# Gated triangle multiplication, then gated row mixing with layer norm

A Trainium2 kernel in Tile, and a series of changes to it. Each change is traced through the code, then its result is given.

The first phase loads `x` in chunks of 16 rows. VectorE takes `bn_stats` and `bn_aggr`, GpSimd turns the variance into `rs`, TensorE transposes and multiplies by `wz`, and gated products gather in `lr` before a store to the DRAM tile `lr_d`. The second phase reads `lr_d` one channel at a time, forms a product over `kb` in PSUM and stores it to `core_d`. The third phase calls `tick` once per row and four times more, with up to five rows in flight as `r0` to `r4`, and stores four finished rows at a time. Tiles rotate through the `bufs` slots of their tags, and the waits between engines come from tracked reads and writes of each tile.

## The inputs

The reference program's inputs, by name, type and shape:

~~~text
x: float32 [1, 384, 384, 128]
L0_conv_norm_g: float32 [128]
L0_conv_norm_b: float32 [128]
L0_conv_Wl: float32 [128, 128]
L0_conv_bl: float32 [128]
L0_conv_Wlg: float32 [128, 128]
L0_conv_blg: float32 [128]
L0_conv_Wr: float32 [128, 128]
L0_conv_br: float32 [128]
L0_conv_Wrg: float32 [128, 128]
L0_conv_brg: float32 [128]
L0_conv_onorm_g: float32 [128]
L0_conv_onorm_b: float32 [128]
L0_conv_Wout: float32 [128, 128]
L0_conv_bout: float32 [128]
L0_conv_Wg: float32 [128, 128]
L0_conv_bg: float32 [128]
L1_conv_W_left: float32 [128, 128]
L1_conv_b_left: float32 [128]
L1_conv_W_right: float32 [128, 128]
L1_conv_b_right: float32 [128]
L1_conv_W_gate: float32 [128, 128]
L1_conv_b_gate: float32 [128]
L1_conv_W_eq: float32 [128, 128]
L1_conv_b_eq: float32 [128]
L1_conv_W_out: float32 [128, 128]
L1_conv_b_out: float32 [128]
L1_conv_ln_scale: float32 [128]
L1_conv_ln_bias: float32 [128]
~~~

## The kernel

This version passes the check below.

~~~python
from contextlib import ExitStack
import concourse.bass as bass
import concourse.tile as tile
from concourse import mybir
from concourse.masks import make_identity
from concourse._compat import with_exitstack
F32 = mybir.dt.float32
AF = mybir.ActivationFunctionType
ALU = mybir.AluOpType
PSUM = bass.MemoryType.PSUM
DRAM = bass.MemoryType.DRAM
P = 128
EPS = 1e-5
@with_exitstack
def triangle_then_gated_row_kernel(ctx: ExitStack, tc: tile.TileContext, a: dict, out: bass.AP):
    nc = tc.nc
    x = a["x"].rearrange("b i j c -> (b i) j c")
    y = out.rearrange("b i j c -> (b i) j c")
    N, _, C = x.shape
    H = a["L0_conv_Wl"].shape[1]
    assert C == P and H == P and N % P == 0
    NB = N // P
    G = 64
    NG = N // G
    XR = 16
    RG = 4
    cpool = ctx.enter_context(tc.tile_pool(name="const", bufs=1))
    dpool = ctx.enter_context(tc.tile_pool(name="scratch", bufs=1, space=DRAM))
    lr_d = dpool.tile([H, N, N, 2], F32, name="lr_d")
    core_d = dpool.tile([N, H, N], F32, name="core_d")
    def const(shape, name):
        return cpool.tile(shape, F32, tag=name, name=name)
    def load(dst, src):
        nc.sync.dma_start(out=dst, in_=src)
    def column(name):
        t = const([P, 1], "col_" + name)
        load(t, a[name].rearrange("(p o) -> p o", o=1))
        return t
    def matrix(name):
        t = const([P, P], "mat_" + name)
        load(t, a[name])
        return t
    ident = const([P, P], "ident")
    make_identity(nc, ident)
    avg = const([P, P], "avg")
    nc.vector.memset(avg, 1.0 / P)
    mhalf = const([P, XR], "mhalf")
    nc.vector.memset(mhalf, -0.5)
    wcat = const([P, 4 * H], "wcat")
    bcat = const([1, 4 * H], "bcat")
    for n, (w, b) in enumerate((("Wl", "bl"), ("Wr", "br"), ("Wlg", "blg"), ("Wrg", "brg"))):
        load(wcat[:, n * H:(n + 1) * H], a["L0_conv_" + w])
        load(bcat[:, n * H:(n + 1) * H], a["L0_conv_" + b].rearrange("(o h) -> o h", o=1))
    g0, b0 = column("L0_conv_norm_g"), column("L0_conv_norm_b")
    go, bo = column("L0_conv_onorm_g"), column("L0_conv_onorm_b")
    wout0, bout0 = matrix("L0_conv_Wout"), column("L0_conv_bout")
    wg0, bg0 = matrix("L0_conv_Wg"), column("L0_conv_bg")
    wleft, bleft = matrix("L1_conv_W_left"), column("L1_conv_b_left")
    weq, beq = matrix("L1_conv_W_eq"), column("L1_conv_b_eq")
    wright, bright = matrix("L1_conv_W_right"), column("L1_conv_b_right")
    wgate, bgate = matrix("L1_conv_W_gate"), column("L1_conv_b_gate")
    wout1, bout1 = matrix("L1_conv_W_out"), column("L1_conv_b_out")
    lns, lnb = const([P, C], "lns"), const([P, C], "lnb")
    load(lns, a["L1_conv_ln_scale"].partition_broadcast(P))
    load(lnb, a["L1_conv_ln_bias"].partition_broadcast(P))
    wz = const([P, 4 * H], "wz")
    wc = const([P, C], "wc")
    bz = const([P, 1], "bz")
    with tc.tile_pool(name="prep", bufs=1) as pp, tc.tile_pool(name="prep_ps", bufs=1, space=PSUM) as ps:
        d = pp.tile([P, 1], F32, name="d")
        nc.vector.tensor_sub(d, b0, g0)
        m1 = pp.tile([P, P], F32, name="m1")
        nc.vector.tensor_scalar(m1, avg, d, None, ALU.mult)
        p1 = ps.tile([P, 4 * H], F32, name="p1")
        nc.tensor.matmul(p1, lhsT=m1, rhs=wcat, start=True, stop=False)
        nc.tensor.matmul(p1, lhsT=avg[0:1, :], rhs=bcat, start=False, stop=True)
        nc.vector.scalar_tensor_tensor(wz, wcat, g0, p1, ALU.mult, ALU.add)
        m2 = pp.tile([P, P], F32, name="m2")
        nc.vector.tensor_scalar(m2, avg, go, -1.0, ALU.mult, ALU.mult)
        p2 = ps.tile([P, C], F32, name="p2")
        nc.tensor.matmul(p2, lhsT=m2, rhs=wout0, start=True, stop=True)
        nc.vector.scalar_tensor_tensor(wc, wout0, go, p2, ALU.mult, ALU.add)
        p3 = ps.tile([P, 1], F32, name="p3")
        nc.tensor.matmul(p3, lhsT=wout0, rhs=bo, start=True, stop=True)
        nc.vector.tensor_add(bz, p3, bout0)
        nc.vector.tensor_add(wleft, wleft, weq)
        nc.vector.tensor_add(bleft, bleft, beq)
        nc.vector.tensor_scalar(bright, bright, float(N), None, ALU.mult)
    with tc.tile_pool(name="p1x", bufs=3) as xp, tc.tile_pool(name="p1lr", bufs=2) as lrp, \
         tc.tile_pool(name="p1w", bufs=3) as wp, \
         tc.tile_pool(name="p1t", bufs=2, space=PSUM) as tps, \
         tc.tile_pool(name="p1p", bufs=3, space=PSUM) as pps:
        chunks = [(ig, kb, c) for ig in range(NG) for kb in range(NB) for c in range(G // XR)]
        NQ = XR // 4
        loaded, normed = {}, {}
        def load_chunk(n):
            if n < len(chunks):
                ig, kb, c = chunks[n]
                i0 = ig * G + c * XR
                xt = xp.tile([P, XR, C], F32, tag="xt", name="xt")
                load(xt, x[i0:i0 + XR, kb * P:(kb + 1) * P, :].rearrange("i k c -> k i c"))
                loaded[n] = xt
        lr = {}
        def stats(n, q):
            if q == 0:
                normed[n] = [wp.tile(s, F32, tag=t, name=t) for t, s in
                             (("st", [P, XR, 6]), ("mv", [P, XR, 2]), ("rs", [P, XR]))]
            st, mv, rs = normed[n]
            for r in range(4 * q, 4 * q + 4):
                nc.vector.bn_stats(st[:, r, :], loaded[n][:, r, :])
                nc.vector.bn_aggr(mv[:, r, :], st[:, r, :])
            if q == NQ - 1:
                nc.gpsimd.tensor_scalar(rs, mv[:, :, 1], EPS, 1.0, ALU.add, ALU.mult)
                nc.gpsimd.tensor_tensor(rs, rs, mhalf[:, :XR], ALU.pow)
        def front(n, q):
            xt, (_, mv, rs) = loaded[n], normed[n]
            z = wp.tile([P, 4, C], F32, tag="z", name="z")
            pt = tps.tile([P, 4, P], F32, tag="pt", name="pt")
            for r in range(4):
                rr = 4 * q + r
                nc.vector.tensor_scalar(
                    z[:, r, :], xt[:, rr, :], mv[:, rr, 0:1], rs[:, rr:rr + 1], ALU.subtract, ALU.mult
                )
                nc.tensor.transpose(pt[:, r, :], z[:, r, :], ident)
            zt = wp.tile([P, 4, P], F32, tag="zt", name="zt")
            nc.scalar.activation(zt, pt, AF.Identity, bias=1.0)
            return zt
        def back(n, q, zt):
            ig, kb, c = chunks[n]
            if c == 0 and q == 0:
                lr[ig, kb] = lrp.tile([P, H, G, 2], F32, tag="lr", name="lr")
            t = lr[ig, kb]
            for h2 in range(2):
                pr = pps.tile([P, 2, 4 * H], F32, tag="pr", name="pr")
                for r in range(2):
                    nc.tensor.matmul(pr[:, r, :], lhsT=zt[:, 2 * h2 + r, :], rhs=wz, start=True, stop=True)
                sg = wp.tile([P, 2, 2 * H], F32, tag="sg", name="sg")
                nc.scalar.activation(sg, pr[:, :, 2 * H:], AF.Sigmoid)
                i0 = c * XR + 4 * q + 2 * h2
                nc.vector.tensor_tensor(
                    t[:, :, i0:i0 + 2, :].rearrange("k h i s -> k i s h"),
                    pr[:, :, :2 * H].rearrange("k i (s h) -> k i s h", s=2),
                    sg.rearrange("k i (s h) -> k i s h", s=2),
                    ALU.mult,
                )
            if c == G // XR - 1 and q == NQ - 1:
                nc.sync.dma_start(
                    out=lr_d[:, kb * P:(kb + 1) * P, ig * G:(ig + 1) * G, :].rearrange("h k i s -> k h (i s)"),
                    in_=lr.pop((ig, kb)).rearrange("k h i s -> k h (i s)"),
                )
        for n in range(3):
            load_chunk(n)
        steps = [(n, q) for n in range(len(chunks)) for q in range(NQ)]
        for k in range(NQ + 1):
            stats(*steps[k])
        zt = front(*steps[0])
        for k, (n, q) in enumerate(steps):
            ahead = front(*steps[k + 1]) if k + 1 < len(steps) else None
            back(n, q, zt)
            if k + NQ + 1 < len(steps):
                stats(*steps[k + NQ + 1])
            zt = ahead
            if q == NQ - 1:
                del loaded[n], normed[n]
                load_chunk(n + 3)
    with tc.tile_pool(name="p2in", bufs=4) as inp, tc.tile_pool(name="p2out", bufs=3) as op, \
         tc.tile_pool(name="p2ps", bufs=2, space=PSUM) as ps:
        loaded = {}
        def load_h(h):
            if h < H:
                t = inp.tile([P, NB, N, 2], F32, tag="lrh", name="lrh")
                load(t.rearrange("p b i s -> p b (i s)"), lr_d[h].rearrange("(b p) i s -> p b (i s)", p=P))
                loaded[h] = t
        for h in range(3):
            load_h(h)
        for h in range(H):
            load_h(h + 3)
            t = loaded.pop(h)
            pc = ps.tile([P, NB, 512], F32, tag="pc", name="pc")
            ct = op.tile([P, NB, N], F32, tag="ct", name="ct")
            for ib in range(NB):
                for kb in range(NB):
                    nc.tensor.matmul(
                        pc[:, ib, :N], lhsT=t[:, kb, ib * P:(ib + 1) * P, 0], rhs=t[:, kb, :, 1],
                        start=(kb == 0), stop=(kb == NB - 1),
                    )
                if ib % 2 == 0:
                    nc.vector.tensor_copy(ct[:, ib, :], pc[:, ib, :N])
                else:
                    nc.scalar.copy(ct[:, ib, :], pc[:, ib, :N])
            nc.sync.dma_start(out=core_d[:, h, :].rearrange("(b p) j -> p b j", p=P), in_=ct)
    with tc.tile_pool(name="p3in", bufs=3) as inp, tc.tile_pool(name="p3out", bufs=3) as op, \
         tc.tile_pool(name="p3w", bufs=3) as wp, tc.tile_pool(name="p3s", bufs=4) as sp, \
         tc.tile_pool(name="p3ps", bufs=4, space=PSUM) as ps, \
         tc.tile_pool(name="p3ps2", bufs=2, space=PSUM) as ps2:
        def bank(name):
            return ps.tile([P, 512], F32, tag="bank", name=name)
        def work(name):
            return wp.tile([P, N], F32, tag=name, name=name)
        cols = [slice(b * P, (b + 1) * P) for b in range(NB)]
        loaded, rows = {}, {}
        yts = {}
        def load_rows(i0):
            if i0 < N:
                xt = inp.tile([P, RG, NB, C], F32, tag="xt", name="xt")
                load(xt, x[i0:i0 + RG].rearrange("i (b p) c -> p i b c", p=P))
                ct = inp.tile([P, RG, N], F32, tag="ct", name="ct")
                load(ct, core_d[i0:i0 + RG].rearrange("i h j -> h i j"))
                loaded[i0] = xt, ct
        def block_stats(mv, src):
            st = sp.tile([P, NB, 6], F32, tag="st", name="st")
            for b in range(NB):
                nc.vector.bn_stats(st[:, b, :], src[:, cols[b]])
                nc.vector.bn_aggr(mv[:, b, :], st[:, b, :])
        def tick(t):
            r0, r1, r2, r3, r4 = (rows.get(t - d) for d in range(5))
            mv = sp.tile([P, 2, NB, 2], F32, tag="mv", name="mv")
            rs = sp.tile([P, 2, NB], F32, tag="rs", name="rs")
            if r1:
                pg = bank("pg")
                nc.tensor.matmul(pg[:, :N], lhsT=wg0, rhs=r1["xT"], start=True, stop=True)
                gT = work("gT")
                nc.scalar.activation(gT, pg[:, :N], AF.Sigmoid, bias=bg0)
            if r3:
                py = ps2.tile([P, 512], F32, tag="py", name="py")
                for s in cols:
                    nc.tensor.matmul(py[:, s], lhsT=r3["u"][:, s], rhs=r3["wo"], start=True, stop=False)
                    nc.tensor.matmul(
                        py[:, s], lhsT=r3["res"][:, s], rhs=ident, start=False, stop=True, is_transpose=True
                    )
                block_stats(mv[:, 1], py)
                r3.update(py=py, mv=mv, rs=rs)
            if r2:
                pl, pg2 = bank("pl"), bank("pg2")
                nc.tensor.matmul(pl[:, N:N + 1], lhsT=wright, rhs=r2["tot"], start=True, stop=True)
                nc.tensor.matmul(pg2[:, :N], lhsT=wgate, rhs=r2["x1T"], start=True, stop=True)
                nc.tensor.matmul(pl[:, :N], lhsT=wleft, rhs=r2["x1T"], start=True, stop=True)
                g2 = work("g2")
                nc.scalar.activation(g2, pg2[:, :N], AF.Sigmoid, bias=bgate)
                rsum = sp.tile([P, 1], F32, tag="rsum", name="rsum")
                nc.vector.tensor_add(rsum, pl[:, N:N + 1], bright)
                wo = wp.tile([P, C], F32, tag="wo", name="wo")
                nc.gpsimd.tensor_scalar(wo, wout1, rsum, 1.0, ALU.mult, ALU.mult)
                res = work("res")
                nc.vector.tensor_scalar(res, r2["x1T"], bout1, None, ALU.add)
                u = work("u")
                nc.vector.scalar_tensor_tensor(u, pl[:, :N], bleft, g2, ALU.add, ALU.mult)
                r2.update(u=u, wo=wo, res=res)
            if r0:
                pxt, pcn = bank("pxt"), bank("pcn")
                pr = ps2.tile([P, 512], F32, tag="pr", name="pr")
                for b, s in enumerate(cols):
                    nc.tensor.transpose(pcn[:, s], r0["c"][:, s], ident)
                for b, s in enumerate(cols):
                    nc.tensor.transpose(pxt[:, s], r0["x"][:, b, :], ident)
                for s in cols:
                    nc.tensor.matmul(pr[:, s], lhsT=r0["c"][:, s], rhs=wc, start=True, stop=True)
                xT = work("xT")
                sums = sp.tile([P, 2], F32, tag="sums", name="sums")
                nc.scalar.activation(xT, pxt[:, :N], AF.Identity, accum_out=sums[:, 0:1])
                block_stats(mv[:, 0], pcn)
                r0.update(xT=xT, sums=sums, pr=pr, rs0=rs)
            lo, hi = (0 if r0 else 1), (2 if r3 else 1)
            if lo < hi:
                nc.gpsimd.tensor_scalar(rs[:, lo:hi], mv[:, lo:hi, :, 1], EPS, 1.0, ALU.add, ALU.mult)
                nc.gpsimd.tensor_tensor(
                    rs[:, lo:hi], rs[:, lo:hi], mhalf[:, :(hi - lo) * NB].rearrange("p (a b) -> p a b", b=NB), ALU.pow
                )
            if r1:
                v = work("v")
                pvt = bank("pvt")
                for b, s in enumerate(cols):
                    nc.scalar.activation(v[:, s], r1["pr"][:, s], AF.Identity, scale=r1["rs0"][:, 0, b:b + 1])
                    nc.tensor.transpose(pvt[:, s], v[:, s], ident)
                gz, x1T = work("gz"), work("x1T")
                tot = sp.tile([P, 1], F32, tag="tot", name="tot")
                nc.vector.scalar_tensor_tensor(
                    gz, pvt[:, :N], bz, gT, ALU.add, ALU.mult, accum_out=r1["sums"][:, 1:2]
                )
                nc.vector.tensor_add(x1T, gz, r1["xT"])
                nc.vector.tensor_add(tot, r1["sums"][:, 0:1], r1["sums"][:, 1:2])
                r1.update(x1T=x1T, tot=tot)
            if r4:
                mv4, rs4, yt = r4["mv"][:, 1], r4["rs"][:, 1], r4["y"]
                nm = sp.tile([P, NB], F32, tag="nm", name="nm")
                nc.vector.scalar_tensor_tensor(nm, mv4[:, :, 0], -1.0, rs4, ALU.mult, ALU.mult)
                for b, s in enumerate(cols):
                    nc.scalar.activation(
                        yt[:, b, :], r4["py"][:, s], AF.Identity, bias=nm[:, b:b + 1], scale=rs4[:, b:b + 1]
                    )
                nc.gpsimd.tensor_tensor(yt, yt, lns.unsqueeze(1).to_broadcast([P, NB, C]), ALU.mult)
                nc.gpsimd.tensor_tensor(yt, yt, lnb.unsqueeze(1).to_broadcast([P, NB, C]), ALU.add)
        load_rows(0)
        load_rows(RG)
        for t in range(N + 4):
            if t < N:
                r = t % RG
                if r == 0:
                    load_rows(t + 2 * RG)
                    xt, ct = loaded.pop(t)
                    yt = op.tile([P, RG, NB, C], F32, tag="yt", name="yt")
                    yts[t] = yt
                rows[t] = {"x": xt[:, r], "c": ct[:, r], "y": yt[:, r]}
            tick(t)
            done = t - 4
            rows.pop(done, None)
            if done >= 0 and done % RG == RG - 1:
                i0 = done - RG + 1
                nc.sync.dma_start(out=y[i0:i0 + RG].rearrange("i (b p) c -> p i b c", p=P), in_=yts.pop(i0))
_INS = [
    "x",
    "L0_conv_norm_g", "L0_conv_norm_b", "L0_conv_Wl", "L0_conv_bl", "L0_conv_Wlg", "L0_conv_blg",
    "L0_conv_Wr", "L0_conv_br", "L0_conv_Wrg", "L0_conv_brg", "L0_conv_onorm_g", "L0_conv_onorm_b",
    "L0_conv_Wout", "L0_conv_bout", "L0_conv_Wg", "L0_conv_bg",
    "L1_conv_W_left", "L1_conv_b_left", "L1_conv_W_right", "L1_conv_b_right", "L1_conv_W_gate",
    "L1_conv_b_gate", "L1_conv_W_eq", "L1_conv_b_eq", "L1_conv_W_out", "L1_conv_b_out",
    "L1_conv_ln_scale", "L1_conv_ln_bias",
]
def kernel(**inputs):
    import numpy as np
    import concourse.bacc as bacc
    from concourse.bass_utils import run_bass_kernel_spmd
    nc = bacc.Bacc("TRN2", target_bir_lowering=False, num_devices=1)
    arrays, aps = {}, {}
    for name in _INS:
        v = np.ascontiguousarray(inputs[name])
        arrays[f"in_{name}_dram"] = v
        aps[name] = nc.dram_tensor(f"in_{name}_dram", v.shape, mybir.dt.from_np(v.dtype), kind="ExternalInput").ap()
    out = nc.dram_tensor("out_0_dram", inputs["x"].shape, F32, kind="ExternalOutput").ap()
    with tile.TileContext(nc) as tc:
        triangle_then_gated_row_kernel(tc, aps, out)
    r = run_bass_kernel_spmd(nc, [arrays], core_ids=[0])
    return r.results[0]["out_0_dram"]
~~~

## The check

Each version is built for the chip and then run in the instruction-level simulator with its race detector on. The run must end, and the outputs must be finite and agree with the reference within bounds. A version can fail by a data race (a PSUM bank conflict among them), a semaphore race, a deadlock, NaN or inf, wrong values, a read of memory that it has not written, or a refusal by the build. The simulator fills memory that was never written with NaN and refuses most reads of bytes that still belong to an earlier tile. Tile gives a tile its slot at its first write; tiles of one tag take their slots in the order in which the code first writes them, while other ready work may be reordered; a deadlock over slots is found when the kernel is built.

## Change 1, to the kernel above

~~~diff
--- before.py
+++ after.py
@@ -108,6 +108,7 @@
             st, mv, rs = normed[n]
             for r in range(4 * q, 4 * q + 4):
                 nc.vector.bn_stats(st[:, r, :], loaded[n][:, r, :])
+            for r in range(4 * q, 4 * q + 4):
                 nc.vector.bn_aggr(mv[:, r, :], st[:, r, :])
             if q == NQ - 1:
                 nc.gpsimd.tensor_scalar(rs, mv[:, :, 1], EPS, 1.0, ALU.add, ALU.mult)
@@ -211,6 +212,7 @@
             st = sp.tile([P, NB, 6], F32, tag="st", name="st")
             for b in range(NB):
                 nc.vector.bn_stats(st[:, b, :], src[:, cols[b]])
+            for b in range(NB):
                 nc.vector.bn_aggr(mv[:, b, :], st[:, b, :])
         def tick(t):
             r0, r1, r2, r3, r4 = (rows.get(t - d) for d in range(5))
@@ -327,7 +329,7 @@
         arrays[f"in_{name}_dram"] = v
         aps[name] = nc.dram_tensor(f"in_{name}_dram", v.shape, mybir.dt.from_np(v.dtype), kind="ExternalInput").ap()
     out = nc.dram_tensor("out_0_dram", inputs["x"].shape, F32, kind="ExternalOutput").ap()
-    with tile.TileContext(nc) as tc:
+    with tile.TileContext(nc, schedule_with_timeline_sim=True) as tc:
         triangle_then_gated_row_kernel(tc, aps, out)
     r = run_bass_kernel_spmd(nc, [arrays], core_ids=[0])
     return r.results[0]["out_0_dram"]
~~~

The change splits the `bn_stats` and `bn_aggr` calls of `stats` and `block_stats` into two loops each and builds the kernel with `schedule_with_timeline_sim=True`. Two things are to be checked: whether each `bn_aggr` reads only the `st` entries that its own `bn_stats` has written, and whether the order the scheduler now picks lets every rotating tile get its slot and keeps the accumulation in `py` intact.

In `stats` the first loop over `range(4 * q, 4 * q + 4)` writes four `st[:, r, :]` entries and the second reads the same four. In `block_stats` both loops cover `range(NB)` of one fresh `st`. Each read-after-write on `st` is tracked and gets its wait, so every `bn_aggr` reads an entry already filled.

First writes within a tag keep code order, so a slot's holder is always an earlier tile. In `bank`, four slots, a tick writes `pg`, `pl`, `pg2`, `pcn`, `pxt`, `pvt`: the last readers of `pg`, `pl` and `pg2`, which compute `gT`, `u` and `g2`, are printed before the first writes of `pxt` and `pvt`. `py` and `pr` have two slots, and each tile is last read one tick after its writing, before a third is opened. In the other tags too, the tile whose slot is wanted has its last reader printed before the first write that wants it. The earliest unscheduled instruction can therefore always go.

`py` is one 2 KiB bank. The Trainium skill's "PSUM — Partial Sum Buffer" says a group's first matmul clears the written-bits of the whole bank in the quadrants it writes. Accesses to one bank of one tile are serialized in code order, so each block's `start=False` addition lands before the next block's `start=True`.

Verdict: it passes the check.

Result: the version passed the check.

## Change 2, to the kernel above

~~~diff
--- before.py
+++ after.py
@@ -102,6 +102,8 @@
                 loaded[n] = xt
         lr = {}
         def stats(n, q):
+            if n >= len(chunks):
+                return
             if q == 0:
                 normed[n] = [wp.tile(s, F32, tag=t, name=t) for t, s in
                              (("st", [P, XR, 6]), ("mv", [P, XR, 2]), ("rs", [P, XR]))]
@@ -150,15 +152,14 @@
                 )
         for n in range(3):
             load_chunk(n)
+        for q in range(NQ):
+            stats(0, q)
         steps = [(n, q) for n in range(len(chunks)) for q in range(NQ)]
-        for k in range(NQ + 1):
-            stats(*steps[k])
         zt = front(*steps[0])
         for k, (n, q) in enumerate(steps):
             ahead = front(*steps[k + 1]) if k + 1 < len(steps) else None
             back(n, q, zt)
-            if k + NQ + 1 < len(steps):
-                stats(*steps[k + NQ + 1])
+            stats(n + 1, q)
             zt = ahead
             if q == NQ - 1:
                 del loaded[n], normed[n]
~~~

The change runs `stats` for all of chunk 0 before the loop, calls `stats(n + 1, q)` after each `back`, and makes `stats` return past the last chunk. Two things are to be checked: whether `loaded[n + 1]` holds its chunk whenever `stats(n + 1, q)` reads it, and whether `rs` of a chunk is written before the `front` call for that chunk's first quarter reads it.

Three calls of `load_chunk` fill `loaded[0]` to `loaded[2]`. Only after the fourth quarter of chunk n do `del loaded[n], normed[n]` and `load_chunk(n + 3)` run. While chunk n is in work, `loaded` holds n, n + 1 and n + 2 as far as they exist, and past the last chunk `stats` returns. Every `loaded[n + 1]` that `stats` reads is present, so this place holds.

`rs` is written only under `if q == NQ - 1`, that is, for chunk n + 1 in `stats(n + 1, 3)`. Trips k = 0, 1 and 2 call `stats(1, 0)`, `stats(1, 1)` and `stats(1, 2)`, which fill `mv` rows 0 to 11 of chunk 1 and leave its `rs` untouched. Trip k = 3 has (n, q) = (0, 3) and begins with `ahead = front(*steps[k + 1])`, which is `front(1, 0)`. Its `tensor_scalar` reads `rs[:, rr:rr + 1]` for rows 0 to 3. `stats(1, 3)` stands after `back(0, 3)` in that same trip, so tracking places the GpSimd write behind this read. The read meets a tile that nothing has written; on a chip it would scale `z` by leftover bytes.

Verdict: it reads memory that it has not written, or goes out of bounds.

Result: the version read memory that it had not written, or went out of bounds.

~~~text
RuntimeError: Attempt to read data for sbuf tensor rs_248 (id: 52) accessed memory that's uninitialized
~~~

## Change 3, to the kernel above

~~~diff
--- before.py
+++ after.py
@@ -102,6 +102,8 @@
                 loaded[n] = xt
         lr = {}
         def stats(n, q):
+            if n >= len(chunks):
+                return
             if q == 0:
                 normed[n] = [wp.tile(s, F32, tag=t, name=t) for t, s in
                              (("st", [P, XR, 6]), ("mv", [P, XR, 2]), ("rs", [P, XR]))]
@@ -157,8 +159,7 @@
         for k, (n, q) in enumerate(steps):
             ahead = front(*steps[k + 1]) if k + 1 < len(steps) else None
             back(n, q, zt)
-            if k + NQ + 1 < len(steps):
-                stats(*steps[k + NQ + 1])
+            stats(n + 1, q)
             zt = ahead
             if q == NQ - 1:
                 del loaded[n], normed[n]
~~~

The change keeps the `NQ + 1` opening `stats` calls, calls `stats(n + 1, q)` after each `back`, and makes `stats` return past the last chunk. Two things are to be checked: whether `rs` of a chunk is written before that chunk's first `front` call reads it, and whether running `stats(1, 0)` a second time leaves `normed[1]` holding tiles that are completely filled.

`rs` is written only under `if q == NQ - 1`, so for chunk 1 only in `stats(1, 3)`. The opening loop runs `stats(0, 0)` to `stats(0, 3)` and then `stats(1, 0)`. Trips k = 0, 1 and 2 end with `stats(1, 0)`, `stats(1, 1)` and `stats(1, 2)`. Trip k = 3, with (n, q) = (0, 3), starts with `ahead = front(*steps[k + 1])`, which is `front(1, 0)`, and reads `rs[:, rr:rr + 1]` for rows 0 to 3. `stats(1, 3)` stands after `back(0, 3)` in that trip, so the GpSimd write is ordered behind the read.

The second `stats(1, 0)` meets `q == 0` and replaces `normed[1]` by three new tiles. Rows 0 to 3 of the new `st` and `mv` are filled there and rows 4 to 11 in the next two trips, so the `mv` rows that `front(1, 0)` reads are good; the discarded set is read by no `front`. What is missing is the replacing `rs`: it is read before any line has written it. A chip would multiply by whatever bytes lay there.

Verdict: it reads memory that it has not written, or goes out of bounds.

Result: the version read memory that it had not written, or went out of bounds.

~~~text
RuntimeError: Attempt to read data for sbuf tensor rs_259 (id: 54) accessed memory that's uninitialized
~~~
